# A change to a kernel

A Trainium2 kernel in raw Bass. Each change is traced through the code before it is run; then its result is given, and at the end why.

## The inputs

From the reference program:

~~~python
kernel_name = 'mk_vit_tower_cls_d1_tok_img768_r4_5011b3'
~~~

The reference program's inputs, by name, type and shape:

~~~text
x: float32 [32, 1, 96, 96]
cls_tok: float32 [1, 1, 192]
L0_tok_W: float32 [192, 256]
L0_attn_ln1_w: float32 [192]
L0_attn_ln1_b: float32 [192]
L0_attn_ln2_w: float32 [192]
L0_attn_ln2_b: float32 [192]
L0_attn_decay: float32 [192]
L0_attn_first: float32 [192]
L0_attn_Wk_a: float32 [192, 192]
L0_attn_Wv_a: float32 [192, 192]
L0_attn_Wr_a: float32 [192, 192]
L0_attn_Wo_a: float32 [192, 192]
L0_attn_Wk_f: float32 [768, 192]
L0_attn_Wv_f: float32 [192, 768]
L0_attn_Wr_f: float32 [192, 192]
L0_ffn_router_w: float32 [16, 192]
L0_ffn_router_b: float32 [16]
L0_ffn_corr_bias: float32 [16]
L0_ffn_gWg: float32 [16, 192, 96]
L0_ffn_gbg: float32 [16, 96]
L0_ffn_gWu: float32 [16, 192, 96]
L0_ffn_gbu: float32 [16, 96]
L0_ffn_gWd: float32 [16, 96, 192]
L0_ffn_gbd: float32 [16, 192]
L0_ffn_sWg: float32 [192, 192]
L0_ffn_sbg: float32 [192]
L0_ffn_sWu: float32 [192, 192]
L0_ffn_sbu: float32 [192]
L0_ffn_sWd: float32 [192, 192]
L0_ffn_sbd: float32 [192]
~~~

## The kernel

This version passes the check below. Parts that the changes do not touch are left out, as marked.

~~~python
from contextlib import ExitStack
import concourse.bass as bass
from concourse import mybir
F32, F32R, I32 = mybir.dt.float32, mybir.dt.float32r, mybir.dt.int32
ALU, ACT = mybir.AluOpType, mybir.ActivationFunctionType
AXX = mybir.AxisListType.X
BATCH, SIDE, PATCH, C = 32, 6, 16, 192
T = SIDE * SIDE + 1
PIX = PATCH * PATCH
GROUPS = 4
IMGS = BATCH // GROUPS
N = IMGS * T
TILES = 3
TP = -(-N // TILES // 2) * 2
TS = [0, (N - TP) // 4 * 2, N - TP]
HID = 4 * C
UPS = HID // 128
EXPERTS, INNER, EGROUPS, TOPG, TOPK = 16, 96, 4, 2, 4
EPG = EXPERTS // EGROUPS
ECH = EXPERTS * INNER // 128
SCH = 2
SCALE = 2.5
EPS = 1e-5
NEG = -1e38
CROWS = 65
CLS = 33
RSQRT_SEED = float(0x5F3759DF)
NB = N // 2
WK = N + NB
BLOCKS = (slice(0, N), slice(N, WK))
def _pieces():
    yield ("cls", CLS, 1, C, False)
    yield ("mask", CLS, 1, N, False)
    yield from ((m, 128, 2, 128 + 3 * 64, True) for m in ("k", "v", "r"))
    yield ("rf", 128, 2, C, True)
    yield from ((f"up{i}", 128, 2, HID // 2, True) for i in range(2))
    yield ("router", 128, 2, EXPERTS, True)
    yield ("sgu", 128, 2, 2 * C, True)
    yield ("bd", CROWS, 1, C, False)
    yield from ((f"sel{i}", CROWS, ECH // 2, 128, False) for i in range(2))
    yield from ((f"egu{i}", 128, 2, 512, True) for i in range(ECH // 2))
WHOLE = [("tok", 128, 2), ("o", 128, 2), ("down", 128, UPS), ("sd", INNER, SCH), ("ed", 128, ECH)]
PIECES = list(_pieces())
PIECE_AT = {p[0]: n for n, p in enumerate(PIECES)}
RING, RING_COLS = 4, 2 * 512
def build(nc, A):
    ctx = ExitStack()
    with ctx:
        def sb(name, shape, dt=F32):
            return ctx.enter_context(nc.sbuf_tensor(name, shape, dt))
        def pb(name, shape):
            return ctx.enter_context(nc.psum_tensor(name, shape, F32))
        def sem(name):
            return ctx.enter_context(nc.semaphore(name))
        per_group, raised_before = {}, {}
        def counted(name, n, before_first=0):
            s = sem(name)
            per_group[s] = n
            raised_before[s] = before_first
            return s
        def at(s, g, n):
            return g * per_group[s] + (raised_before[s] + n)
        hi = {p[0]: sb(f"hi_{p[0]}", [p[1], p[2], p[3]], F32R) for p in PIECES}
        lo = {p[0]: sb(f"lo_{p[0]}", [p[1], p[2], p[3]], F32R) for p in PIECES if p[4]}
        whole = {name: sb(f"w_{name}", [p, n, C]) for name, p, n in WHOLE}
        raw = [sb(f"raw{i}", [128, RING_COLS]) for i in range(RING)]
        ident = sb("ident", [128, 128], F32R)
        ones_e = sb("ones_e", [TP, EXPERTS])
        columns = sb("columns", [128, sum(n for _, n in COLUMNS)])
        column, k = {}, 0
        for name, n in COLUMNS:
# ... lines 72 to 79 left out
        before = router_rows[:, 2 * EXPERTS:].rearrange("p (i j) -> p i j", j=EGROUPS)
# ... lines 81 to 91 left out
        stack_e = sb("stack_e", [128, 3, N], F32R)
        small = [None, *(dict((n, sb(n + i, shape, dt)) for n, shape, dt in (
            ("stats", [TP, TILES, 6], F32), ("mv", [TP, TILES, 2], F32), ("var", [TP, 2, TILES], F32),
            ("rstd", [TP, 2, TILES], F32), ("ny", [TP, 2, TILES], F32), ("seed", [TP, 2, TILES], I32),
            ("shift", [TP, 2, TILES], F32))) for i in "123")]
        K, KF, V, R = (sb(n, [128, WK]) for n in ("K", "KF", "V", "R"))
        M = [sb("Mf", [128, WK + 1]), sb("Mb", [128, WK + 1])]
        E1 = [sb("E1f", [128, WK]), sb("E1b", [128, WK])]
        SB = [sb("SBf", [128, WK + 1]), sb("SBb", [128, WK + 1])]
        SA = [sb("SAf", [128, WK + 1]), sb("SAb", [128, WK + 1])]
        top, own = sb("top", [128, WK]), sb("own", [128, WK])
        Z = sb("Z", [128, 2, N])
        AFTER = (slice(1, WK + 1), slice(0, WK))
        BEFORE = (slice(0, WK), slice(1, WK + 1))
        act, hid = sb("act", [128, 2, N]), sb("hid", [128, 2, N])
        relu, mix_hid = sb("relu", [128, N]), sb("mix_hid", [128, 2, N])
        sc, sfc, tmp_e, sel_e, eqs = (sb(n, [TP, TILES, EXPERTS]) for n in ("sc", "sfc", "tmp_e", "sel_e", "eqs"))
        pa, pb2, pc, pd = (sb(n, [TP, TILES, EGROUPS]) for n in ("pa", "pb2", "pc", "pd"))
        cmp1, cmp2 = (sb(n, [TP, TILES, EGROUPS, EGROUPS]) for n in ("cmp1", "cmp2"))
        top8 = sb("top8", [TP, TILES, 8])
        cnt = sb("cnt", [TP, TILES])
        ones48 = sb("ones48", [TP, TILES, CROWS])
        c48 = sb("c48", [TP, TILES, CROWS], F32R)
        cT = sb("cT", [CROWS, N], F32R)
        PF = pb("PF", [128, 2, 512])
        PQ = pb("PQ", [128, 512])
        PG = pb("PG", [128, 3, 512])
        PA = pb("PA", [128, 2, 512])
# ... lines 120 to 122 left out
        consts_done = sem("consts_done")
        setup_v = sem("setup_v")
        whole_in = {name: sem(f"in_{name}") for name, _, _ in WHOLE}
        rstd_ready, act_norm, norm_ready, pe_transposed, act_high, act_full, stack_ready = (
            [None, *(counted(f"{n}{i}", k) for i in (1, 2, 3))] for n, k in (
                ("rstd_ready", 1), ("act_norm", TILES), ("norm_ready", 1), ("pe_transposed", 2),
                ("act_high", 2), ("act_full", 2), ("stack_ready", 2)))
        pat_in = counted("pat_in", 16)
        pe_tok = counted("pe_tok", 1)
# ... lines 132 to 165 left out
        block = ctx.enter_context(nc.Block())
        BANKS = ((0, 0, 2), (1, 2, 3))
        def rows(P, bank, a, b):
            return P[0:TP, bank, 0:(b - a) * C].rearrange("p (t c) -> p t c", c=C)
        def tile_out(P, t):
            return P[0:TP, t // 2, (t % 2) * C:(t % 2 + 1) * C]
        def since(engine, s, g):
            if not (isinstance(g, int) and g == 0):
                engine.wait_ge(s, at(s, g, 0))
        @block.sync
        def _(sp):
            def piece(n):
                name, prt, slots, cols, _ = PIECES[n]
                if n >= RING:
                    sp.wait_ge(lo_done, n - RING + 1)
                sp.dma_start(raw[n % RING][0:prt, 0:slots * cols],
                             A[f"w_{name}"]).then_inc(raw_in[n % RING], 16)
            def unsplit(name):
                sp.dma_start(whole[name][:, :, :], A[f"w_{name}"]).then_inc(whole_in[name], 16)
            def patches(g):
                sp.dma_start(pat[:, :, :], A["patches"][bass.ds(g, 1)].rearrange("a p k n -> (a p) k n")).then_inc(pat_in, 16)
            def store(g):
                sp.wait_ge(out_ready, at(out_ready, g, 2))
                for t in range(TILES):
                    skip = TS[t - 1] + TP - TS[t] if t else 0
                    sp.dma_start(A["out"][bass.ds(g, 1), TS[t] + skip:TS[t] + TP, :].rearrange("a p c -> (a p) c"),
                                 rows_out[skip:TP, t, :]).then_inc(out_stored, 16)
            patches(0)
            unsplit("tok")
            for n in range(4):
                piece(n)
            unsplit("o")
            for n in range(4, 8):
                piece(n)
            unsplit("down")
            sp.wait_ge(pe_tok, at(pe_tok, 0, 1))
            patches(1)
            for n in range(8, 10):
                piece(n)
            unsplit("sd")
            for n in range(10, 13):
                piece(n)
            unsplit("ed")
            for n in range(13, len(PIECES)):
                piece(n)
            with sp.Fori(2, GROUPS) as g:
                sp.wait_ge(pe_tok, at(pe_tok, g - 1, 1))
                patches(g)
            with sp.Fori(0, GROUPS) as g:
                store(g)
            sp.wait_ge(out_stored, at(out_stored, GROUPS, 0))
        @block.gpsimd
        def _(pool):
            for n, (name, prt, slots, cols, has_lo) in enumerate(PIECES):
                src = raw[n % RING][0:prt, 0:slots * cols].rearrange("p (s c) -> p s c", s=slots)
                pool.wait_ge(hi_done, n + 1)
                if n:
                    pool.wait_ge(lo_done, n)
                if name in ("bd", "cls"):
                    low = slice(32, 64) if name == "bd" else slice(32, CLS)
                    nc.gpsimd.tensor_tensor(hi[name][low, :, :], src[low], hi[name][low, :, :].bitcast(F32),
                                            ALU.subtract).then_inc(lo_done, 1)
                elif not has_lo:
                    nc.gpsimd.memset(nothing[:, n:n + 1], 0.0).then_inc(lo_done, 1)
                else:
                    nc.gpsimd.tensor_tensor(lo[name][:, :, :], src, hi[name][:, :, :].bitcast(F32),
                                            ALU.subtract).then_inc(lo_done, 1)
        def advance(tracks, order):
            for track, upto in order:
                if track not in tracks:
                    continue
                if isinstance(upto, int):
                    for _ in range(upto):
                        next(tracks[track], None)
                else:
                    for name in tracks[track]:
                        if name == upto:
                            break
            for rest in tracks.values():
                for _ in rest:
                    pass
        def pipeline(engine, tracks, order):
            advance({name: tracks[name](engine, 0) for name in ("F", "W") if name in tracks}, order)
            advance({"F": tracks["F"](engine, 1), "M": tracks["M"](engine, 0)}, order)
            with engine.Fori(0, GROUPS - 2) as g:
                advance({"Y": tracks["Y"](engine, g), "M": tracks["M"](engine, g + 1), "F": tracks["F"](engine, g + 2)}, order)
            advance({"Y": tracks["Y"](engine, GROUPS - 2), "M": tracks["M"](engine, GROUPS - 1, False)}, order)
            advance({"Y": tracks["Y"](engine, GROUPS - 1)}, order)
        def act_high_parts(act_e):
            for n, (name, prt, slots, cols, _) in enumerate(PIECES):
                act_e.wait_ge(raw_in[n % RING], 16 * (n // RING + 1))
                nc.scalar.activation(hi[name][:, :, :], raw[n % RING][0:prt, 0:slots * cols].rearrange("p (s c) -> p s c", s=slots),
                                     ACT.Copy).then_inc(hi_done, 1)
                yield
        def act_norm_rows(act_e, g, n, x, col=0):
            for t in range(TILES):
                nc.scalar.activation(norm[n][:, t, 0:C], x[:, t, :], ACT.Identity, bias=small[n]["shift"][:, col, t:t + 1],
                                     scale=small[n]["rstd"][:, col, t:t + 1]).then_inc(act_norm[n], 1)
            act_e.wait_ge(act_norm[n], at(act_norm[n], g, TILES))
            nc.scalar.activation(norm[n][:, :, C:256], norm[n][:, :, 128:C], ACT.Copy).then_inc(norm_ready[n], 1)
        def act_stack(act_e, g, n, affine):
            for k in range(2):
                act_e.wait_ge(pe_transposed[n], at(pe_transposed[n], g, k + 1))
                for dst, done in ((stack[n], act_high[n]), (full[n], act_full[n])):
                    if affine:
                        nc.scalar.activation(dst[:, k, :], PF[:, k, 0:N], ACT.Identity, bias=ln_b[:, n - 1, k:k + 1],
                                             scale=ln_w[:, n - 1, k:k + 1]).then_inc(done, 1)
                    else:
                        nc.scalar.activation(dst[:, k, :], PF[:, k, 0:N], ACT.Copy).then_inc(done, 1)
# ... lines 275 to 310 left out
        def act_mid(act_e, g, beside=True):
# ... lines 312 to 364 left out
        def _(act_e):
            act_e.dma_start(columns[:, :], A["columns"]).then_inc(consts_in, 16)
            act_e.dma_start(router_rows[:, :], A["router_rows"].broadcast_to([TP, 2 * EXPERTS + EGROUPS * EGROUPS])).then_inc(consts_in, 16)
            high = act_high_parts(act_e)
            def weights(act_e, g):
                yield from high
            pipeline(act_e, {"F": act_front, "M": act_mid, "Y": act_experts, "W": weights}, ACT_ORDER)
        V_ = nc.vector
        def stepper(v, g, sem, spare):
            count, spares = [0], [0]
            def step(ins):
                count[0] += 1
                ins.then_inc(sem, 1)
            def settle():
                v.wait_ge(sem, at(sem, g, count[0]))
            def do(ins):
                step(ins)
                settle()
            def settle_apart():
                settle()
                V_.memset(spare[:, spares[0]:spares[0] + 1], 0.0)
                spares[0] += 1
            return step, settle, do, settle_apart, count
        def moments(steps, n, x):
            step, settle, do, settle_apart, _ = steps
            stats, mv, var = (small[n][k] for k in ("stats", "mv", "var"))
            for t in range(TILES):
                step(V_.bn_stats(stats[:, t, :], x[:, t, :]))
            settle_apart()
            for t in range(TILES):
                step(V_.bn_aggr(mv[:, t, :], stats[:, t, :]))
            yield
            settle()
            step(V_.tensor_scalar(var[:, 0, :], mv[:, :, 1], EPS, None, ALU.add))
            yield
            settle()
        def rsqrt(steps, n, cols):
            step, settle, do, _, _ = steps
            var, rstd, ny, seed = (small[n][k][:, 0:cols, :] for k in ("var", "rstd", "ny", "seed"))
            step(V_.tensor_scalar(seed, var.bitcast(I32), 1, None, ALU.logical_shift_right))
            yield
            settle()
            step(V_.tensor_scalar(rstd.bitcast(I32), seed, -1.0, RSQRT_SEED, ALU.mult, ALU.add))
            yield
            settle()
            for _ in range(3):
                step(V_.tensor_tensor(ny, rstd, rstd, ALU.mult))
                yield
                settle()
                step(V_.scalar_tensor_tensor(ny, ny, -0.5, var, ALU.mult, ALU.mult))
                yield
                settle()
                step(V_.scalar_tensor_tensor(rstd, ny, 1.5, rstd, ALU.add, ALU.mult))
                yield
                settle()
        def shift_rows(n):
            V_.scalar_tensor_tensor(small[n]["shift"][:, 0, :], small[n]["mv"][:, :, 0], -1.0, small[n]["rstd"][:, 0, :],
                                    ALU.mult, ALU.mult).then_inc(rstd_ready[n], 1)
        def split_low(v, g, n):
            v.wait_ge(act_high[n], at(act_high[n], g, 2))
            v.wait_ge(act_full[n], at(act_full[n], g, 2))
            V_.tensor_tensor(stack[n][:, 2, :], full[n][:, 0, :], stack[n][:, 0, :].bitcast(F32), ALU.subtract).then_inc(stack_ready[n], 1)
            up = slice(64, 128)
            V_.tensor_tensor(stack[n][up, 1, :], full[n][up, 1, :], stack[n][up, 1, :].bitcast(F32), ALU.subtract).then_inc(stack_ready[n], 1)
        def dve_front(v, g):
            steps = stepper(v, g, front_step, spare_v[:, 0:4])
            step, settle, do, settle_apart, count = steps
            mv, var, rstd, shift = (small[1][k] for k in ("mv", "var", "rstd", "shift"))
            v.wait_ge(tok_out, at(tok_out, g, 2))
            yield from moments(steps, 1, h0)
            step(V_.reciprocal(var[:, 1, :], var[:, 0, :]))
            yield
            settle()
            step(V_.tensor_tensor(var[:, 1, :], var[:, 1, :], mv[:, :, 1], ALU.mult))
            yield
            settle()
            do(V_.tensor_scalar(var[:, 1, :], var[:, 1, :], EPS, None, ALU.add))
            yield from rsqrt(steps, 1, 2)
            step(V_.tensor_tensor(rstd[:, 1, :], rstd[:, 0, :], rstd[:, 1, :], ALU.mult))
            yield
            settle()
            V_.scalar_tensor_tensor(shift[:, :, :], mv[:, None, :, 0].broadcast_to([TP, 2, TILES]), -1.0, rstd[:, :, :],
                                    ALU.mult, ALU.mult).then_inc(rstd_ready[1], 1)
            yield "ln1"
            split_low(v, g, 1)
            yield "tr1"
            def run(x, d):
                return x if d == 0 else x[:, ::-1]
# ... lines 453 to 521 left out
            for z, x in ((Z[:, 0, :], (slice(0, 128), BLOCKS[0])),
                         (Z[0:64, 1, 0:NB], (slice(0, 64), BLOCKS[1])), (Z[64:128, 1, NB:N], (slice(64, 128), BLOCKS[1]))):
                V_.tensor_tensor(z, K[x], top[x], ALU.mult).then_inc(z_ready, 1)
            yield "z"
            v.wait_ge(pe_o, at(pe_o, g, 1))
# ... lines 527 to 531 left out
            settle()
            V_.tensor_tensor(base[:, :, :], h0[:, :, :], x1[:, :, :], ALU.add).then_inc(x1_ready, 1)
            assert count[0] == per_group[front_step], count
            yield "x1"
        def dve_mid(v, g, beside=True):
            steps = stepper(v, g, mid_step, spare_v[:, 4:8])
            step, settle, do, settle_apart, count = steps
            v.wait_ge(x1_ready, at(x1_ready, g, 1))
            yield from moments(steps, 2, x1)
            yield from rsqrt(steps, 2, 1)
            shift_rows(2)
            yield "ln2"
            split_low(v, g, 2)
            yield "tr2"
# ... lines 546 to 553 left out
            yield
            settle()
            yield from moments(steps, 3, h1)
            yield from rsqrt(steps, 3, 1)
            shift_rows(3)
            yield "ln3"
            split_low(v, g, 3)
            yield "tr3"
            v.wait_ge(pe_router, at(pe_router, g, 1))
            E3 = [TP, TILES, EXPERTS]
            V_.tensor_tensor(sc[:, :, :], PQ[0:TP, 0:TILES * EXPERTS].rearrange("p (t e) -> p t e", e=EXPERTS),
                             rbias[:, None, :].broadcast_to(E3), ALU.add).then_inc(logits_ready, 1)
            yield "logits"
            v.wait_ge(act_score, at(act_score, g, 1))
            do(V_.tensor_scalar(sc[:, :, :], sc[:, :, :], 1.0, 0.5, ALU.add, ALU.mult))
            step(V_.tensor_tensor(sfc[:, :, :], sc[:, :, :], cbias[:, None, :].broadcast_to(E3), ALU.add))
            yield
            settle()
            quad = sfc[:, :, :].rearrange("p t (g e) -> p t g e", e=EPG)
            q = [quad[:, :, :, i] for i in range(EPG)]
            P_, S_ = tmp_e[:, :, 0:EGROUPS], tmp_e[:, :, EGROUPS:2 * EGROUPS]
            step(V_.tensor_tensor(pa[:, :, :], q[0], q[1], ALU.max))
            step(V_.tensor_tensor(pb2[:, :, :], q[0], q[1], ALU.min))
            step(V_.tensor_tensor(pc[:, :, :], q[2], q[3], ALU.max))
            step(V_.tensor_tensor(pd[:, :, :], q[2], q[3], ALU.min))
            settle()
            step(V_.tensor_tensor(P_, pa[:, :, :], pc[:, :, :], ALU.max))
            step(V_.tensor_tensor(S_, pa[:, :, :], pc[:, :, :], ALU.min))
            do(V_.tensor_tensor(pb2[:, :, :], pb2[:, :, :], pd[:, :, :], ALU.max))
            step(V_.tensor_tensor(S_, S_, pb2[:, :, :], ALU.max))
            yield
            settle()
            step(V_.tensor_tensor(pa[:, :, :], P_, S_, ALU.add))
            yield
            settle()
            G4 = [TP, TILES, EGROUPS, EGROUPS]
            other, mine = pa[:, :, None, :].broadcast_to(G4), pa[:, :, :, None].broadcast_to(G4)
            step(V_.tensor_tensor(cmp1[:, :, :, :], other, mine, ALU.is_gt))
            step(V_.tensor_tensor(cmp2[:, :, :, :], other, mine, ALU.is_equal))
            yield
            settle()
            step(V_.tensor_tensor(cmp2[:, :, :, :], cmp2[:, :, :, :], before[:, None, :, :].broadcast_to(G4), ALU.mult))
            yield
            settle()
            step(V_.tensor_tensor(cmp1[:, :, :, :], cmp1[:, :, :, :], cmp2[:, :, :, :], ALU.add))
            yield
            settle()
            step(V_.tensor_reduce(pa[:, :, :], cmp1[:, :, :, :], AXX, ALU.add))
            yield
            settle()
            step(V_.tensor_scalar(pa[:, :, :], pa[:, :, :], float(TOPG), None, ALU.is_lt))
            yield
            settle()
            step(V_.tensor_tensor(quad, quad, pa[:, :, :, None].broadcast_to([TP, TILES, EGROUPS, EPG]), ALU.mult))
            settle_apart()
            for t in range(TILES):
                step(V_.max(top8[:, t, :], sfc[:, t, :]))
            yield
            settle()
            fourth = top8[:, :, TOPK - 1:TOPK].broadcast_to(E3)
            step(V_.tensor_tensor(sel_e[:, :, :], sfc[:, :, :], fourth, ALU.is_gt))
            step(V_.tensor_tensor(eqs[:, :, :], sfc[:, :, :], fourth, ALU.is_equal))
            yield
            settle()
            step(V_.tensor_reduce(cnt[:, :], sel_e[:, :, :], AXX, ALU.add))
            yield
            settle()
            for t in range(TILES):
                step(V_.tensor_tensor_scan(tmp_e[:, t, :], ones_e[:, :], eqs[:, t, :], cnt[:, t:t + 1], ALU.mult, ALU.add))
            yield
            settle()
            step(V_.scalar_tensor_tensor(tmp_e[:, :, :], tmp_e[:, :, :], float(TOPK), eqs[:, :, :], ALU.is_le, ALU.mult))
            yield
            settle()
            step(V_.tensor_tensor(sel_e[:, :, :], sel_e[:, :, :], tmp_e[:, :, :], ALU.add))
            yield
            settle()
            step(V_.tensor_tensor(sc[:, :, :], sc[:, :, :], sel_e[:, :, :], ALU.mult))
            yield
            settle()
            step(V_.tensor_reduce(cnt[:, :], sc[:, :, :], AXX, ALU.add))
# ... lines 635 to 641 left out
            yield
            settle()
            since(v, pe_cT, g)
            step(V_.tensor_copy(c48[:, :, 0:EXPERTS], sc[:, :, :]))
            do(V_.tensor_copy(c48[:, :, 2 * EXPERTS:3 * EXPERTS], sc[:, :, :]))
            V_.tensor_tensor(c48[:, :, EXPERTS:2 * EXPERTS], sc[:, :, :], c48[:, :, 0:EXPERTS].bitcast(F32),
                             ALU.subtract).then_inc(c_ready, 1)
            assert count[0] == per_group[mid_step], count
            yield "routed"
        def dve_experts(v, g):
            yield "load"
            for n in range(SCH + ECH):
# ... lines 654 to 658 left out
                else:
                    bias = eub[:, n - SCH:n - SCH + 1]
                    first_bank, j = 2 * n % 3, n - SCH
                    if first_bank < 2:
                        gates = act[:, i, :].rearrange("p (h n) -> p h n", h=2)
                        V_.tensor_tensor(gates, gates, PG[:, first_bank:first_bank + 2, N:N + NB], ALU.mult).then_inc(gates_done, 2)
                    else:
                        for h, b in enumerate((2, 0)):
# ... lines 667 to 676 left out
            for bank, a, b in BANKS:
                V_.tensor_tensor(rows_out[:, a:b, :], rows_out[:, a:b, :], rows(PA, bank, a, b), ALU.add).then_inc(out_ready, 1)
            yield "end"
        @block.vector
        def _(v):
            count = [0]
            def setup(ins):
                count[0] += 1
                ins.then_inc(setup_v, 1)
            for d in range(2):
                edge = 0 if d == 0 else WK
                for a in (M[d], SA[d], SB[d]):
                    setup(nc.vector.memset(a[:, edge:edge + 1], 0.0))
            nc.vector.memset(spare_v[:, 2:3], 0.0).then_inc(out_ready, 1)
            nc.vector.memset(spare_v[:, 3:4], 0.0).then_inc(out_stored, 1)
            nc.vector.memset(spare_v[:, 1:2], 0.0).then_inc(pe_down, 1)
            setup(nc.vector.memset(own[:, :], 0.0))
            setup(nc.vector.memset(ones_e[:, :], 1.0))
            setup(nc.vector.memset(Z[:, 1, :], 0.0))
            setup(nc.vector.memset(ones48[:, :, :], 0.0))
            v.wait_ge(setup_v, count[0])
            for row in (3 * EXPERTS, 64):
                setup(nc.vector.memset(ones48[:, :, row:row + 1], 1.0))
            v.wait_ge(setup_v, count[0])
            setup(nc.vector.tensor_copy(c48[:, :, :], ones48[:, :, :]))
            v.wait_ge(consts_in, 16 * 2)
            setup(nc.vector.tensor_copy(ident[:, :], ident32[:, :]))
            setup(nc.vector.tensor_scalar(decay[:, :], decay[:, :], 1.0 / T, None, ALU.mult))
            setup(nc.vector.tensor_scalar(first[:, :], first[:, :], 1.0 / T, None, ALU.mult))
            v.wait_ge(setup_v, count[0])
            for a in (dec_f, dec_b):
                for h, s in enumerate(BLOCKS):
                    setup(nc.vector.tensor_scalar(a[:, s], own[:, s], decay[:, h:h + 1], None, ALU.add))
            v.wait_ge(setup_v, count[0])
            setup(nc.vector.memset(dec_f[:, 0:WK:T], NEG))
            nc.vector.memset(dec_b[:, T - 1:WK:T], NEG).then_inc(consts_done, 1)
            v.wait_ge(setup_v, count[0])
            v.wait_ge(consts_done, 1)
            pipeline(v, {"F": dve_front, "M": dve_mid, "Y": dve_experts}, DVE_ORDER)
        mm = nc.tensor.matmul
        def need(pe, name):
            pe.wait_ge(lo_done, PIECE_AT[name] + 1)
        def from_stack(out, x, name, cols, tokens=slice(0, N), opens=True, more=False):
            w_hi, w_lo = hi[name], lo[name]
            for p, slot in enumerate((0, 1, 0)):
                mm(out, w_hi[:, slot, cols], x[:, p, tokens], start=(opens and p == 0), stop=False, skip_group_check=True)
            for p in range(2):
                last = mm(out, w_lo[:, p, cols], x[:, p, tokens], start=False, stop=(p == 1 and not more), skip_group_check=True)
            return last
        def rows_from_stack(out, opens, x, name, cols):
            w_hi, w_lo = hi[name], lo[name]
            for t in range(TILES):
                for p, slot in enumerate((0, 1, 0)):
                    mm(out(t), x[:, p, TS[t]:TS[t] + TP], w_hi[:, slot, cols],
                       start=(p == 0 and t in opens), stop=False, skip_group_check=True)
                for p in range(2):
                    last = mm(out(t), x[:, p, TS[t]:TS[t] + TP], w_lo[:, p, cols],
                              start=False, stop=(p == 1), skip_group_check=True)
            return last
        def down(P, src, w, start, stop):
            for t in range(TILES):
                last = mm(tile_out(P, t), src[:, TS[t]:TS[t] + TP], w, start=start and t != 1, stop=stop, skip_group_check=True)
            return last
        def transposes(pe, g, n):
            pe.wait_ge(norm_ready[n], at(norm_ready[n], g, 1))
            for k in range(2):
                for t in range(TILES):
                    last = nc.tensor.transpose(PF[:, k, TS[t]:TS[t] + TP], norm[n][:, t, k * 128:(k + 1) * 128], ident32[0:TP, 0:TP])
                last.then_inc(pe_transposed[n], 1)
        def pe_front(pe, g):
# ... lines 747 to 761 left out
            for n, name in enumerate(("k", "v", "r")):
# ... lines 763 to 767 left out
                P = PF[:, n % 2, :]
# ... lines 769 to 783 left out
        def pe_mid(pe, g, beside=True):
# ... lines 785 to 795 left out
            def up(m):
                need(pe, f"up{m // 3}")
                if m == 0:
                    since(pe, act_cT, g)
                else:
                    pe.wait_ge(act_relu, at(act_relu, g, m))
                from_stack(PQ[:, 0:N], stack[2], f"up{m // 3}", slice(m % 3 * 128, (m % 3 + 1) * 128)).then_inc(pe_up, 1)
            def mix(m):
                if m == 0:
                    pe.wait_ge(act_rf, at(act_rf, g, 1))
                pe.wait_ge(act_square, at(act_square, g, m + 1))
                down(PF, mix_hid[:, m % 2, :], whole["down"][:, m, :], m == 0, m == UPS - 1).then_inc(pe_mix, 1)
# ... lines 808 to 824 left out
        def pe_experts(pe, g):
# ... lines 826 to 832 left out
            def units(n, u):
                P = PG[:, (2 * n + u) % 3, :]
                if n < SCH:
                    name, first_col, width = "sgu", n * 2 * INNER, INNER
                    need(pe, name)
                else:
                    j = n - SCH
                    name, first_col, width = f"egu{j // 2}", (j % 2) * 256, 128
                    need(pe, name)
                    mm(P[:, N:N + NB], hi[f"sel{j // 6}"][:, j % 6, :], cT[:, u * NB:(u + 1) * NB], start=True, stop=True)
                from_stack(P[0:width, 0:N], stack_e, name, slice(first_col + u * width, first_col + (u + 1) * width)
                           ).then_inc(pe_value if u else pe_gate, 1)
            def expert_down(n):
                w = whole["sd"][:, n, :] if n < SCH else whole["ed"][:, n - SCH, :]
                pe.wait_ge(hid_ready, at(hid_ready, g, n + 1))
                down(PA, hid[0:(INNER if n < SCH else 128), n % 2, :], w, n == 0, n == SCH + ECH - 1).then_inc(pe_down, 1)
# ... lines 849 to 879 left out
        def _(pe):
            pipeline(pe, {"F": pe_front, "M": pe_mid, "Y": pe_experts}, PE_ORDER)
COLUMNS = (("ln_w", 4), ("ln_b", 4), ("decay", 2), ("first", 2), ("egb", ECH), ("eub", ECH), ("sgb", SCH), ("sub", SCH), ("ident", 128))
FRONT_STEPS, MID_STEPS = 52, 75
def _order(*parts):
    entries = (e.split(":") for part in parts for e in part.split())
    return [(track, int(step) if step.isdigit() else step) for track, step in entries]
PE_ORDER = _order(
# ... lines 888 to 899 left out
    "Y:e11 M:logits",
    "Y:e12 F:o",
    "Y:e13",
)
ACT_ORDER = _order(
    "W:2 F:tok W:4 Y:load Y:e0 M:ln2",
    "Y:e1 M:tr2 F:ln1 W:1",
    "Y:e2 W:2",
# ... lines 908 to 917 left out
    "Y:e13",
)
DVE_ORDER = _order(
    "M:ln2 F:8",
    "Y:e0 F:ln1",
    "Y:e1 M:tr2",
    "Y:e2",
# ... lines 925 to 930 left out
    "Y:e9 F:1 M:ln3",
    "Y:e10 F:5 M:tr3",
    "Y:e11 F:z M:logits",
    "Y:e12 M:10",
    "Y:e13 F:x1 M:routed",
)
def _stack(w):
    import numpy as np
    wt = w.T
    return np.stack([wt[0:128], np.concatenate([wt[128:192]] * 2)], axis=1)
def _by_channel(x):
    import numpy as np
    x = x.reshape(C)
    return np.stack([x[0:128], np.concatenate([x[128:192]] * 2)], axis=1)
def kernel(**inputs):
# ... lines 946 to 948 left out
    I = {k: np.asarray(v) for k, v in inputs.items()}
# ... lines 950 to 958 left out
    p = np.arange(ECH * 128) // INNER
    sel = np.concatenate([(p == np.arange(EXPERTS)[:, None])] * 2 + [np.zeros((CROWS - 2 * EXPERTS, ECH * 128), bool)]).astype(np.float32)
    a["w_sel0"], a["w_sel1"] = sel[:, :ECH * 64], sel[:, ECH * 64:]
    before = (np.arange(EGROUPS)[None, :] < np.arange(EGROUPS)[:, None]).astype(np.float32)
    a["router_rows"] = np.concatenate([I["L0_ffn_router_b"].reshape(-1), I["L0_ffn_corr_bias"].reshape(-1), before.reshape(-1)])[None]
    col = {"ident": np.eye(128, dtype=np.float32)}
    for n in "wb":
# ... lines 966 to 992 left out
    for name, prt, slots, cols, _ in PIECES:
# ... lines 994 to 996 left out
    A = {k: nc.dram_tensor(f"in_{k}", arrays[f"in_{k}"].shape, F32, kind="ExternalInput").ap() for k in a}
    A["out"] = nc.dram_tensor("out", (GROUPS, N, C), F32, kind="ExternalOutput").ap()
# ... lines 999 to 1002 left out
~~~

## The check

Each version is built for the chip and then run in the instruction-level simulator with its race detector on. The run must end, and the outputs must be finite and agree with the reference within bounds. A version can fail by a data race, a semaphore race, a deadlock, NaN or inf, wrong values, a read of memory that it has not written, or a refusal by the build. The simulator fills memory that was never written with NaN and refuses most reads of bytes that still belong to an earlier tile.

## Change 1, to the kernel above

~~~diff
--- before.py
+++ after.py
@@ -24,7 +24,8 @@
 NEG = -1e38
 CROWS = 65
 CLS = 33
-RSQRT_SEED = float(0x5F3759DF)
+PAD, TAKEN = -1e30, -2e30
+SLOTS = EXPERTS + 8 - TOPK
 NB = N // 2
 WK = N + NB
 BLOCKS = (slice(0, N), slice(N, WK))
@@ -65,7 +66,6 @@
         whole = {name: sb(f"w_{name}", [p, n, C]) for name, p, n in WHOLE}
         raw = [sb(f"raw{i}", [128, RING_COLS]) for i in range(RING)]
         ident = sb("ident", [128, 128], F32R)
-        ones_e = sb("ones_e", [TP, EXPERTS])
         columns = sb("columns", [128, sum(n for _, n in COLUMNS)])
         column, k = {}, 0
         for name, n in COLUMNS:
@@ -92,8 +92,8 @@
         stack_e = sb("stack_e", [128, 3, N], F32R)
         small = [None, *(dict((n, sb(n + i, shape, dt)) for n, shape, dt in (
             ("stats", [TP, TILES, 6], F32), ("mv", [TP, TILES, 2], F32), ("var", [TP, 2, TILES], F32),
-            ("rstd", [TP, 2, TILES], F32), ("ny", [TP, 2, TILES], F32), ("seed", [TP, 2, TILES], I32),
-            ("shift", [TP, 2, TILES], F32))) for i in "123")]
+            ("rstd", [TP, 2, TILES], F32), ("shift", [TP, 2, TILES], F32))) for i in "123")]
+        minus_half = sb("minus_half", [TP, 2, TILES])
         K, KF, V, R = (sb(n, [128, WK]) for n in ("K", "KF", "V", "R"))
         M = [sb("Mf", [128, WK + 1]), sb("Mb", [128, WK + 1])]
         E1 = [sb("E1f", [128, WK]), sb("E1b", [128, WK])]
@@ -105,10 +105,12 @@
         BEFORE = (slice(0, WK), slice(1, WK + 1))
         act, hid = sb("act", [128, 2, N]), sb("hid", [128, 2, N])
         relu, mix_hid = sb("relu", [128, N]), sb("mix_hid", [128, 2, N])
-        sc, sfc, tmp_e, sel_e, eqs = (sb(n, [TP, TILES, EXPERTS]) for n in ("sc", "sfc", "tmp_e", "sel_e", "eqs"))
-        pa, pb2, pc, pd = (sb(n, [TP, TILES, EGROUPS]) for n in ("pa", "pb2", "pc", "pd"))
-        cmp1, cmp2 = (sb(n, [TP, TILES, EGROUPS, EGROUPS]) for n in ("cmp1", "cmp2"))
-        top8 = sb("top8", [TP, TILES, 8])
+        sc, sfc = (sb(n, [TP, TILES, EXPERTS]) for n in ("sc", "sfc"))
+        kept, left = (sb(n, [TP, TILES, SLOTS]) for n in ("kept", "left"))
+        pair_max, pair_sum = (sb(n, [TP, TILES, EGROUPS, 2]) for n in ("pair_max", "pair_sum"))
+        apart, beside_sum, group_score, rank = (sb(n, [TP, TILES, EGROUPS]) for n in ("apart", "beside_sum", "group_score", "rank"))
+        ahead = sb("ahead", [TP, TILES, EGROUPS, EGROUPS])
+        top8, wanted = (sb(n, [TP, TILES, 8]) for n in ("top8", "wanted"))
         cnt = sb("cnt", [TP, TILES])
         ones48 = sb("ones48", [TP, TILES, CROWS])
         c48 = sb("c48", [TP, TILES, CROWS], F32R)
@@ -123,9 +125,9 @@
         consts_done = sem("consts_done")
         setup_v = sem("setup_v")
         whole_in = {name: sem(f"in_{name}") for name, _, _ in WHOLE}
-        rstd_ready, act_norm, norm_ready, pe_transposed, act_high, act_full, stack_ready = (
+        var_ready, pool_rstd, rstd_ready, act_norm, norm_ready, pe_transposed, act_high, act_full, stack_ready = (
             [None, *(counted(f"{n}{i}", k) for i in (1, 2, 3))] for n, k in (
-                ("rstd_ready", 1), ("act_norm", TILES), ("norm_ready", 1), ("pe_transposed", 2),
+                ("var_ready", 1), ("pool_rstd", 1), ("rstd_ready", 1), ("act_norm", TILES), ("norm_ready", 1), ("pe_transposed", 2),
                 ("act_high", 2), ("act_full", 2), ("stack_ready", 2)))
         pat_in = counted("pat_in", 16)
         pe_tok = counted("pe_tok", 1)
@@ -214,8 +216,7 @@
             with sp.Fori(0, GROUPS) as g:
                 store(g)
             sp.wait_ge(out_stored, at(out_stored, GROUPS, 0))
-        @block.gpsimd
-        def _(pool):
+        def pool_low_parts(pool):
             for n, (name, prt, slots, cols, has_lo) in enumerate(PIECES):
                 src = raw[n % RING][0:prt, 0:slots * cols].rearrange("p (s c) -> p s c", s=slots)
                 pool.wait_ge(hi_done, n + 1)
@@ -230,6 +231,23 @@
                 else:
                     nc.gpsimd.tensor_tensor(lo[name][:, :, :], src, hi[name][:, :, :].bitcast(F32),
                                             ALU.subtract).then_inc(lo_done, 1)
+                yield
+        def pool_root(pool, g, n, cols):
+            pool.wait_ge(var_ready[n], at(var_ready[n], g, 1))
+            nc.gpsimd.tensor_tensor(small[n]["rstd"][:, 0:cols, :], small[n]["var"][:, 0:cols, :],
+                                    minus_half[:, 0:cols, :], ALU.pow).then_inc(pool_rstd[n], 1)
+        def pool_front(pool, g):
+            if isinstance(g, int) and g == 0:
+                pool.wait_ge(consts_done, 1)
+            pool_root(pool, g, 1, 2)
+            yield "ln1"
+        def pool_mid(pool, g, beside=True):
+            pool_root(pool, g, 2, 1)
+            yield "ln2"
+            pool_root(pool, g, 3, 1)
+            yield "ln3"
+        def pool_experts(pool, g):
+            yield "end"
         def advance(tracks, order):
             for track, upto in order:
                 if track not in tracks:
@@ -251,6 +269,12 @@
                 advance({"Y": tracks["Y"](engine, g), "M": tracks["M"](engine, g + 1), "F": tracks["F"](engine, g + 2)}, order)
             advance({"Y": tracks["Y"](engine, GROUPS - 2), "M": tracks["M"](engine, GROUPS - 1, False)}, order)
             advance({"Y": tracks["Y"](engine, GROUPS - 1)}, order)
+        @block.gpsimd
+        def _(pool):
+            low = pool_low_parts(pool)
+            def weights(pool, g):
+                yield from low
+            pipeline(pool, {"F": pool_front, "M": pool_mid, "Y": pool_experts, "W": weights}, POOL_ORDER)
         def act_high_parts(act_e):
             for n, (name, prt, slots, cols, _) in enumerate(PIECES):
                 act_e.wait_ge(raw_in[n % RING], 16 * (n // RING + 1))
@@ -395,29 +419,13 @@
                 step(V_.bn_aggr(mv[:, t, :], stats[:, t, :]))
             yield
             settle()
-            step(V_.tensor_scalar(var[:, 0, :], mv[:, :, 1], EPS, None, ALU.add))
-            yield
-            settle()
-        def rsqrt(steps, n, cols):
-            step, settle, do, _, _ = steps
-            var, rstd, ny, seed = (small[n][k][:, 0:cols, :] for k in ("var", "rstd", "ny", "seed"))
-            step(V_.tensor_scalar(seed, var.bitcast(I32), 1, None, ALU.logical_shift_right))
-            yield
-            settle()
-            step(V_.tensor_scalar(rstd.bitcast(I32), seed, -1.0, RSQRT_SEED, ALU.mult, ALU.add))
-            yield
-            settle()
-            for _ in range(3):
-                step(V_.tensor_tensor(ny, rstd, rstd, ALU.mult))
-                yield
+            if n == 1:
+                step(V_.tensor_scalar(var[:, 1, :], mv[:, :, 1], 1.0 + EPS, EPS * EPS, ALU.mult, ALU.add))
                 settle()
-                step(V_.scalar_tensor_tensor(ny, ny, -0.5, var, ALU.mult, ALU.mult))
-                yield
-                settle()
-                step(V_.scalar_tensor_tensor(rstd, ny, 1.5, rstd, ALU.add, ALU.mult))
-                yield
-                settle()
-        def shift_rows(n):
+            V_.tensor_scalar(var[:, 0, :], mv[:, :, 1], EPS, None, ALU.add).then_inc(var_ready[n], 1)
+            yield
+        def shift_rows(v, g, n):
+            v.wait_ge(pool_rstd[n], at(pool_rstd[n], g, 1))
             V_.scalar_tensor_tensor(small[n]["shift"][:, 0, :], small[n]["mv"][:, :, 0], -1.0, small[n]["rstd"][:, 0, :],
                                     ALU.mult, ALU.mult).then_inc(rstd_ready[n], 1)
         def split_low(v, g, n):
@@ -432,17 +440,7 @@
             mv, var, rstd, shift = (small[1][k] for k in ("mv", "var", "rstd", "shift"))
             v.wait_ge(tok_out, at(tok_out, g, 2))
             yield from moments(steps, 1, h0)
-            step(V_.reciprocal(var[:, 1, :], var[:, 0, :]))
-            yield
-            settle()
-            step(V_.tensor_tensor(var[:, 1, :], var[:, 1, :], mv[:, :, 1], ALU.mult))
-            yield
-            settle()
-            do(V_.tensor_scalar(var[:, 1, :], var[:, 1, :], EPS, None, ALU.add))
-            yield from rsqrt(steps, 1, 2)
-            step(V_.tensor_tensor(rstd[:, 1, :], rstd[:, 0, :], rstd[:, 1, :], ALU.mult))
-            yield
-            settle()
+            v.wait_ge(pool_rstd[1], at(pool_rstd[1], g, 1))
             V_.scalar_tensor_tensor(shift[:, :, :], mv[:, None, :, 0].broadcast_to([TP, 2, TILES]), -1.0, rstd[:, :, :],
                                     ALU.mult, ALU.mult).then_inc(rstd_ready[1], 1)
             yield "ln1"
@@ -538,8 +536,7 @@
             step, settle, do, settle_apart, count = steps
             v.wait_ge(x1_ready, at(x1_ready, g, 1))
             yield from moments(steps, 2, x1)
-            yield from rsqrt(steps, 2, 1)
-            shift_rows(2)
+            shift_rows(v, g, 2)
             yield "ln2"
             split_low(v, g, 2)
             yield "tr2"
@@ -554,8 +551,7 @@
             yield
             settle()
             yield from moments(steps, 3, h1)
-            yield from rsqrt(steps, 3, 1)
-            shift_rows(3)
+            shift_rows(v, g, 3)
             yield "ln3"
             split_low(v, g, 3)
             yield "tr3"
@@ -569,66 +565,47 @@
             step(V_.tensor_tensor(sfc[:, :, :], sc[:, :, :], cbias[:, None, :].broadcast_to(E3), ALU.add))
             yield
             settle()
-            quad = sfc[:, :, :].rearrange("p t (g e) -> p t g e", e=EPG)
-            q = [quad[:, :, :, i] for i in range(EPG)]
-            P_, S_ = tmp_e[:, :, 0:EGROUPS], tmp_e[:, :, EGROUPS:2 * EGROUPS]
-            step(V_.tensor_tensor(pa[:, :, :], q[0], q[1], ALU.max))
-            step(V_.tensor_tensor(pb2[:, :, :], q[0], q[1], ALU.min))
-            step(V_.tensor_tensor(pc[:, :, :], q[2], q[3], ALU.max))
-            step(V_.tensor_tensor(pd[:, :, :], q[2], q[3], ALU.min))
-            settle()
-            step(V_.tensor_tensor(P_, pa[:, :, :], pc[:, :, :], ALU.max))
-            step(V_.tensor_tensor(S_, pa[:, :, :], pc[:, :, :], ALU.min))
-            do(V_.tensor_tensor(pb2[:, :, :], pb2[:, :, :], pd[:, :, :], ALU.max))
-            step(V_.tensor_tensor(S_, S_, pb2[:, :, :], ALU.max))
-            yield
-            settle()
-            step(V_.tensor_tensor(pa[:, :, :], P_, S_, ALU.add))
+            pairs = sfc[:, :, :].rearrange("p t (g q i) -> p t g q i", g=EGROUPS, i=2)
+            step(V_.tensor_tensor(pair_max[:, :, :, :], pairs[:, :, :, :, 0], pairs[:, :, :, :, 1], ALU.max))
+            step(V_.tensor_tensor(pair_sum[:, :, :, :], pairs[:, :, :, :, 0], pairs[:, :, :, :, 1], ALU.add))
+            yield
+            settle()
+            step(V_.tensor_tensor(apart[:, :, :], pair_max[:, :, :, 0], pair_max[:, :, :, 1], ALU.add))
+            step(V_.tensor_tensor(beside_sum[:, :, :], pair_sum[:, :, :, 0], pair_sum[:, :, :, 1], ALU.max))
+            yield
+            settle()
+            step(V_.tensor_tensor(group_score[:, :, :], apart[:, :, :], beside_sum[:, :, :], ALU.max))
             yield
             settle()
             G4 = [TP, TILES, EGROUPS, EGROUPS]
-            other, mine = pa[:, :, None, :].broadcast_to(G4), pa[:, :, :, None].broadcast_to(G4)
-            step(V_.tensor_tensor(cmp1[:, :, :, :], other, mine, ALU.is_gt))
-            step(V_.tensor_tensor(cmp2[:, :, :, :], other, mine, ALU.is_equal))
-            yield
-            settle()
-            step(V_.tensor_tensor(cmp2[:, :, :, :], cmp2[:, :, :, :], before[:, None, :, :].broadcast_to(G4), ALU.mult))
-            yield
-            settle()
-            step(V_.tensor_tensor(cmp1[:, :, :, :], cmp1[:, :, :, :], cmp2[:, :, :, :], ALU.add))
-            yield
-            settle()
-            step(V_.tensor_reduce(pa[:, :, :], cmp1[:, :, :, :], AXX, ALU.add))
-            yield
-            settle()
-            step(V_.tensor_scalar(pa[:, :, :], pa[:, :, :], float(TOPG), None, ALU.is_lt))
-            yield
-            settle()
-            step(V_.tensor_tensor(quad, quad, pa[:, :, :, None].broadcast_to([TP, TILES, EGROUPS, EPG]), ALU.mult))
+            other, mine = group_score[:, :, None, :].broadcast_to(G4), group_score[:, :, :, None].broadcast_to(G4)
+            step(V_.tensor_tensor(ahead[:, :, :, :], other, mine, ALU.subtract))
+            yield
+            settle()
+            step(V_.tensor_tensor(ahead[:, :, :, :], ahead[:, :, :, :], before[:, None, :, :].broadcast_to(G4), ALU.is_gt))
+            yield
+            settle()
+            step(V_.tensor_reduce(rank[:, :, :], ahead[:, :, :, :], AXX, ALU.add))
+            yield
+            settle()
+            step(V_.tensor_scalar(rank[:, :, :], rank[:, :, :], float(TOPG), None, ALU.is_lt))
+            yield
+            settle()
+            step(V_.tensor_tensor(kept[:, :, 0:EXPERTS].rearrange("p t (g e) -> p t g e", e=EPG),
+                                  sfc[:, :, :].rearrange("p t (g e) -> p t g e", e=EPG),
+                                  rank[:, :, :, None].broadcast_to([TP, TILES, EGROUPS, EPG]), ALU.mult))
             settle_apart()
             for t in range(TILES):
-                step(V_.max(top8[:, t, :], sfc[:, t, :]))
-            yield
-            settle()
-            fourth = top8[:, :, TOPK - 1:TOPK].broadcast_to(E3)
-            step(V_.tensor_tensor(sel_e[:, :, :], sfc[:, :, :], fourth, ALU.is_gt))
-            step(V_.tensor_tensor(eqs[:, :, :], sfc[:, :, :], fourth, ALU.is_equal))
-            yield
-            settle()
-            step(V_.tensor_reduce(cnt[:, :], sel_e[:, :, :], AXX, ALU.add))
-            yield
-            settle()
+                step(V_.max(top8[:, t, :], kept[:, t, 0:EXPERTS]))
+            yield
+            settle()
+            step(V_.tensor_copy(wanted[:, :, 0:TOPK], top8[:, :, 0:TOPK]))
+            settle_apart()
             for t in range(TILES):
-                step(V_.tensor_tensor_scan(tmp_e[:, t, :], ones_e[:, :], eqs[:, t, :], cnt[:, t:t + 1], ALU.mult, ALU.add))
-            yield
-            settle()
-            step(V_.scalar_tensor_tensor(tmp_e[:, :, :], tmp_e[:, :, :], float(TOPK), eqs[:, :, :], ALU.is_le, ALU.mult))
-            yield
-            settle()
-            step(V_.tensor_tensor(sel_e[:, :, :], sel_e[:, :, :], tmp_e[:, :, :], ALU.add))
-            yield
-            settle()
-            step(V_.tensor_tensor(sc[:, :, :], sc[:, :, :], sel_e[:, :, :], ALU.mult))
+                step(V_.match_replace(left[:, t, :], wanted[:, t, :], kept[:, t, :], TAKEN))
+            yield
+            settle()
+            step(V_.scalar_tensor_tensor(sc[:, :, :], left[:, :, 0:EXPERTS], TAKEN, sc[:, :, :], ALU.is_equal, ALU.mult))
             yield
             settle()
             step(V_.tensor_reduce(cnt[:, :], sc[:, :, :], AXX, ALU.add))
@@ -642,8 +619,9 @@
             yield
             settle()
             since(v, pe_cT, g)
-            step(V_.tensor_copy(c48[:, :, 0:EXPERTS], sc[:, :, :]))
-            do(V_.tensor_copy(c48[:, :, 2 * EXPERTS:3 * EXPERTS], sc[:, :, :]))
+            for k in (0, 2):
+                step(V_.tensor_copy(c48[:, :, k * EXPERTS:(k + 1) * EXPERTS], sc[:, :, :]))
+            settle()
             V_.tensor_tensor(c48[:, :, EXPERTS:2 * EXPERTS], sc[:, :, :], c48[:, :, 0:EXPERTS].bitcast(F32),
                              ALU.subtract).then_inc(c_ready, 1)
             assert count[0] == per_group[mid_step], count
@@ -691,7 +669,9 @@
             nc.vector.memset(spare_v[:, 3:4], 0.0).then_inc(out_stored, 1)
             nc.vector.memset(spare_v[:, 1:2], 0.0).then_inc(pe_down, 1)
             setup(nc.vector.memset(own[:, :], 0.0))
-            setup(nc.vector.memset(ones_e[:, :], 1.0))
+            setup(nc.vector.memset(minus_half[:, :, :], -0.5))
+            setup(nc.vector.memset(kept[:, :, EXPERTS:SLOTS], PAD))
+            setup(nc.vector.memset(wanted[:, :, TOPK:8], PAD))
             setup(nc.vector.memset(Z[:, 1, :], 0.0))
             setup(nc.vector.memset(ones48[:, :, :], 0.0))
             v.wait_ge(setup_v, count[0])
@@ -880,7 +860,7 @@
         def _(pe):
             pipeline(pe, {"F": pe_front, "M": pe_mid, "Y": pe_experts}, PE_ORDER)
 COLUMNS = (("ln_w", 4), ("ln_b", 4), ("decay", 2), ("first", 2), ("egb", ECH), ("eub", ECH), ("sgb", SCH), ("sub", SCH), ("ident", 128))
-FRONT_STEPS, MID_STEPS = 52, 75
+FRONT_STEPS, MID_STEPS = 37, 41
 def _order(*parts):
     entries = (e.split(":") for part in parts for e in part.split())
     return [(track, int(step) if step.isdigit() else step) for track, step in entries]
@@ -901,6 +881,10 @@
     "Y:e12 F:o",
     "Y:e13",
 )
+POOL_ORDER = _order(
+    "W:2 M:ln2 F:ln1",
+    "M:ln3",
+)
 ACT_ORDER = _order(
     "W:2 F:tok W:4 Y:load Y:e0 M:ln2",
     "Y:e1 M:tr2 F:ln1 W:1",
@@ -918,7 +902,7 @@
     "Y:e13",
 )
 DVE_ORDER = _order(
-    "M:ln2 F:8",
+    "M:ln2 F:2",
     "Y:e0 F:ln1",
     "Y:e1 M:tr2",
     "Y:e2",
@@ -931,7 +915,7 @@
     "Y:e9 F:1 M:ln3",
     "Y:e10 F:5 M:tr3",
     "Y:e11 F:z M:logits",
-    "Y:e12 M:10",
+    "Y:e12 M:6",
     "Y:e13 F:x1 M:routed",
 )
 def _stack(w):
@@ -959,7 +943,7 @@
     p = np.arange(ECH * 128) // INNER
     sel = np.concatenate([(p == np.arange(EXPERTS)[:, None])] * 2 + [np.zeros((CROWS - 2 * EXPERTS, ECH * 128), bool)]).astype(np.float32)
     a["w_sel0"], a["w_sel1"] = sel[:, :ECH * 64], sel[:, ECH * 64:]
-    before = (np.arange(EGROUPS)[None, :] < np.arange(EGROUPS)[:, None]).astype(np.float32)
+    before = np.where(np.arange(EGROUPS)[None, :] < np.arange(EGROUPS)[:, None], -np.finfo(np.float32).tiny, 0).astype(np.float32)
     a["router_rows"] = np.concatenate([I["L0_ffn_router_b"].reshape(-1), I["L0_ffn_corr_bias"].reshape(-1), before.reshape(-1)])[None]
     col = {"ident": np.eye(128, dtype=np.float32)}
     for n in "wb":
~~~

### Trace

1. Hunks in order.
   - Constants: `RSQRT_SEED` goes; `PAD`, `TAKEN` and `SLOTS` = 16+8-4 = 20 arrive.
   - Buffers: `ones_e`, `ny`, `seed`, `tmp_e`, `sel_e`, `eqs`, `pa`..`pd`, `cmp1`, `cmp2` go; `minus_half`, `kept`, `left`, `pair_max`, `pair_sum`, `apart`, `beside_sum`, `group_score`, `rank`, `ahead`, `wanted` arrive.
   - Semaphores: `var_ready` and `pool_rstd`, three each, one per group.
   - GpSimd: the low-part loop becomes a track; `pool_root` does the inverse root; the block calls `pipeline`.
   - Vector: `moments`, `shift_rows`, front and mid lose the Newton chain and wait on `pool_rstd`.
   - Router: group score, rank and top-4 choice rewritten with `match_replace`.
   - c48 copies become a loop; setup memsets change; step constants become 37 and 41; `POOL_ORDER` is new; `DVE_ORDER` counts change; `before` holds -tiny or 0.

2. Step constants. Front `moments` had 3+3+1 = 7 steps; it still has 7, because `var[:, 1, :]` is counted and `var[:, 0, :]` is not. Removed are three steps before the root, 2+9 in `rsqrt`, and one product: 15. 52-15 = 37. Mid loses one in each of two `moments` and 11 in each of two `rsqrt`: 24, giving 51. The old router from `pa` to the `sc` product has 28 steps; the new one has 2+2+1+1+1+1+1+1+3+1+3+1 = 18. 51-10 = 41. Both asserts hold.

3. Is the combined root the same number? Old: `var1 = v/(v+e)+e`, and `rstd1` = (v+e)^-1/2 · var1^-1/2, whose square is 1/(v+e·v+e²). New: `1.0 + EPS, EPS * EPS, ALU.mult, ALU.add` gives v(1+e)+e², raised to -0.5. They agree, and the base is positive.

4. Can GpSimd read `var` too early? For n = 1 the `var[:, 1, :]` step is followed by `settle()`, so it is complete before `V_.tensor_scalar(var[:, 0, :], ...).then_inc(var_ready[n], 1)` issues. That increment fires on completion, and `pool.wait_ge(var_ready[n], at(var_ready[n], g, 1))` is 1 for g=0, 2 for g=1, 4 for g=3. One producer per semaphore. `mv` was settled before both reads.

5. Can ScalarE see an old `rstd`? The pow increments `pool_rstd`; Vector waits for g+1 and only then issues the shift, which increments `rstd_ready`. The chain reaches ScalarE through the same semaphore as before.

6. Reuse in the next group. `var` of g+1 is written by Vector after its wait on `pool_rstd` of g, so GpSimd's read is over. GpSimd writes `rstd` of g+1 after `var_ready` of g+1, which Vector raises after `split_low` of g waited on `act_high` and `act_full`; those follow the transposes and the normalisation that read `rstd`. The shift's own reads precede `rstd_ready` and so the same chain. Further uses inside `act_front` are left out; the moved write still sits behind Vector's unchanged entry waits such as `tok_out`. No open access appears in printed lines.

7. GpSimd operands. `var`, `minus_half` and `rstd` are SBUF, fp32, TP partitions; no PSUM is touched. Both inputs are tensors, and the pow runs per partition, so no core reads another core's partitions. The Trainium skill warns that consecutive Pool instructions are no barrier between cores; the roots depend only on Vector's output. `minus_half` is set under `setup_v`; Vector waits for its count before the memset that raises `consts_done`, and `pool_front` waits for `consts_done` at g = 0.

8. Does the new GpSimd order block start-up? `POOL_ORDER` does two low parts, then waits for `var_ready[1]` of group 0, with 14-odd parts pending. Pieces 0 and 1 are `cls` and `mask`. SP sends pieces 0 to 3 freely, piece 4 needs `lo_done` 1 and piece 5 needs 2; `patches(0)` and `tok` were sent earlier. ScalarE runs `W:2 F:tok W:4`, so `tok` needs two high parts first, and its next four are pieces 2 to 5, all loadable. Piece 6 needs `lo_done` 3, but Vector's moments need only the token output. So the root proceeds, then the other parts. Part of `pe_front` is left out; the printed pieces named for the embedding are the first two. No cycle.

9. Later stages. In F(1)/M(0), GpSimd goes ln2, ln1, ln3. Vector goes `M:ln2 F:2 Y:e0 F:ln1` ... `M:ln3`: the two front yields are those of `moments`, so `var_ready[1]` is raised before `ln1` waits. Loop trips g = 0, 1 keep the same order; the fourth stage has only M, the last only an empty Y. `M:6` after `logits` lies well before `routed`. Lines 925 to 930 of the order are left out.

10. Group score. `pair_max` sums cover one from each pair; `pair_sum` covers both from one pair; the max is the top-two sum. The AP `pairs[:, :, :, :, 0]` has three free dims, as the old `G4` did. Each dependent stage has `settle()`.

11. Rank ties. `ahead` is other minus mine, tested greater than -tiny when other comes first, else 0. An equal pair gives 0 > -tiny, true only for the earlier group. Distinct ordinary scores differ by far more than tiny. `before` keeps its size in `router_rows`.

12. Top-4. `kept[:, :, 16:20]` and `wanted[:, :, 4:8]` are both PAD from setup; each of four PADs consumes one slot. The four wanted values replace first occurrences, so ties go to the lower expert, as the old scan did. `left` is fully written, and `is_equal` against the same fp32 `TAKEN` is a 0/1 mask times `sc`.

13. Ordering and spare columns: `top8` is settled before the copy, `wanted` is settled apart before `match_replace`, `left` is settled before its read. Mid's printed `settle_apart` calls number four (two moments, max, match), filling `spare_v[:, 4:8]` exactly. Lines 546 to 553 and 635 to 641 are left out, as is any use there of removed names.

14. c48: two counted copies then `settle()` is the old effect. Memory falls by about 200 bytes a partition, so no further sum is needed.

15. Nothing found breaks. The riskiest access is GpSimd's write of `rstd` across groups, closed by `pool.wait_ge(var_ready[n], ...)` behind Vector's earlier waits, and on the other side by `v.wait_ge(pool_rstd[n], ...)`. The residual risk is the legality of pow on GpSimd, on which the Trainium skill does not say, and the left-out lines. The forecast is a pass.

Verdict before the run: it passes the check (chance of passing: 82 in 100).

### Result

The version passed the check. It also gave the right result on a Trainium2 chip.

## Why change 1 passed

A near version deadlocked:

~~~text
DeadlockException: Deadlock detected!
simulate(): machine quiescent with 10 timeline(s) still parked — deadlock:
  Core 0: PE waits for DVE, DVE waits for PE.
  The program has branches, so an instruction said to be still to come may never run.
  Core 0: PE is stuck at I-2030 (EventSemaphore, just before kernel.py:710): stack_ready2 (Sem139) is 0 and must be >= 2. DVE I-1057 (TensorTensor, kernel.py:434) would add 1, but comes 5 instructions after I-1050, where DVE is stuck; 5 more instructions would add to it.
[cut]
~~~

From that version to this one:

~~~diff
--- before.py
+++ after.py
@@ -903,5 +903,5 @@
 )
 DVE_ORDER = _order(
-    "M:ln2 F:8",
+    "M:ln2 F:2",
     "Y:e0 F:ln1",
     "Y:e1 M:tr2",
@@ -916,5 +916,5 @@
     "Y:e10 F:5 M:tr3",
     "Y:e11 F:z M:logits",
-    "Y:e12 M:10",
+    "Y:e12 M:6",
     "Y:e13 F:x1 M:routed",
 )
~~~

The easiest thing to break was the integer count in `DVE_ORDER`. `advance` calls `next` that many times, whatever a step contains. With the Newton chain gone, `dve_front` yields twice in `moments`, then gives "ln1", then "tr1". `"M:ln2 F:2"` therefore stops just after `var_ready[1]` is raised, and the named entry `F:ln1` in the next row finds its name.

The near version kept `F:8`. Eight calls pass "ln1" and "tr1", so the later loop `for name in tracks[track]` never meets "ln1" and runs the front track to its end. All of that comes before `M:tr2`, whose `split_low(v, g, 2)` raises `stack_ready[2]`.

The message agrees: PE waits for `stack_ready2` to reach 2 while it is 0. The TensorTensor that would add to it, I-1057, comes 5 instructions after I-1050, where DVE is stuck. DVE likely stands at a late front wait such as `pe_o`; the message does not name it.

`M:10` is likely inert, since ten yields after "logits" still stop before "routed" (not run alone). The deciding rule comes from the code: a count placed before a name must not pass that name.

The trace in hindsight. The forecast was right. Step 9 decided it: "the two front yields are those of `moments`", which recounts correctly, though it never asked what a longer count would do. Step 8 is false in "14-odd parts pending": `PIECES` has 19 entries, so 17 remain after two; its conclusion stands. Step 1's "three each, one per group" is wrong if it is read as a semaphore for each group: the three are one per normalisation (`for i in (1, 2, 3)`), each raised once in every one of the four groups. The recount of step 2 agrees: 37 front steps, 51-10 = 41 mid steps, router 28 to 18. Step 8 guessed that the embedding in `pe_front` needs only the first two pieces, and steps 6, 9 and 13 rested partly on left-out lines. The pass settles those doubts for this version, and the build and chip run settle that pow on GpSimd is accepted.

To carry over. When yields are removed from a generator that an order table advances by count, recount every integer entry and check that it stops before the next named entry of that track; here an overshoot ran the whole track and starved another engine.
